# A change to a kernel

A Trainium2 kernel in raw Bass. Each change is traced through the code before it is run; then its result is given, and at the end why.

## The inputs

The reference program's inputs, by name, type and shape:

~~~text
x: float32 [1250, 1024]
src: int32 [40000]
dst: int32 [40000]
edge_type_8: int32 [40000]
L0_gnn_weight: float32 [8, 1024, 1024]
L0_gnn_root: float32 [1024, 1024]
L0_gnn_bias: float32 [1024]
L0_gnn_w_gate: float32 [2048, 1024]
L0_gnn_b_gate: float32 [1024]
L0_ffn_Wr: float32 [8, 1024]
L0_ffn_br: float32 [8]
L0_ffn_W1: float32 [8, 512, 1024]
L0_ffn_b1: float32 [8, 512]
L0_ffn_W2: float32 [8, 1024, 512]
L0_ffn_b2: float32 [8, 1024]
L0_ffn_gamma: float32 [1024]
L0_ffn_beta: float32 [1024]
~~~

## The kernel

This version passes the check below. Parts that the changes do not touch are left out, as marked.

~~~python
import itertools
from contextlib import ExitStack
import concourse.bass as bass
import concourse.mybir as mybir
from concourse.bass import IndirectOffsetOnAxis
F32 = mybir.dt.float32
F32R = mybir.dt.float32r
F16 = mybir.dt.float16
I32 = mybir.dt.int32
ALU = mybir.AluOpType
ACT = mybir.ActivationFunctionType
AX = mybir.AxisListType
P = 128
N, D, R, E, F = 1250, 1024, 8, 8, 512
# ... lines 15 to 28 left out
BLOCK_T = P
BLOCKS_T = (2 * N + E * (BLOCK_T - 1)) // BLOCK_T
TILES_T = BLOCKS_T
# ... lines 32 to 54 left out
def rows(m):
    return min(P, N - m * P)
def program(nc, x, src, dst, etype, wchunks, bias, b_gate, wr, br, b1, b2, gamma, beta, out):
    ctx = ExitStack()
    with ctx:
# ... lines 60 to 149 left out
        def hi_piece(act, c, s, q):
# ... lines 151 to 156 left out
            act.activation(w_hi[:, s, q * PIECE:(q + 1) * PIECE], raw_piece(c, q), ACT.Copy)\
# ... lines 158 to 179 left out
        with ExitStack() as stage:
# ... lines 181 to 250 left out
            def _(act):
                def hi_parts(m):
                    act.wait_ge(t_done, m + 1)
                    for q in range(2):
                        src_t = four(4 + 2 * (m % 2) + q, rows(m))
                        act.activation(xnT_hi[:, 4 * q:4 * q + 4, m * P:m * P + rows(m)], src_t, ACT.Copy)\
                            .then_inc(hi_done, 1)
                def evac(m):
# ... lines 259 to 261 left out
                    act.activation(stage_y[:rows(m), m % 4, :], bank[m % 4][:rows(m), :], ACT.Copy)\
# ... lines 263 to 378 left out
        with ExitStack() as stage:
# ... lines 380 to 479 left out
            def _(act):
                def chunk(c, s):
                    for m in range(TILES):
# ... lines 483 to 485 left out
                        act.activation(stage_y[:rows(m), t % 4, :], bank[t % 4][:rows(m), :], ACT.Copy)\
# ... lines 487 to 490 left out
                        if p is not None:
# ... lines 492 to 494 left out
                            act.activation(x_hi[:, p % 2, :], x_raw[:, p % 2, :], ACT.Copy).then_inc(x_hi_done, 1)
# ... lines 496 to 554 left out
            def _(v):
# ... lines 556 to 579 left out
                for t in range(TILES):
                    i = v.tensor_scalar(e_mask, e_tile, float(t), 0.0, ALU.is_equal, ALU.add,
                                        accum_out=e_totals[:, t:t + 1])
# ... lines 583 to 708 left out
                def read(n):
                    v.wait_ge(look_done, n + 1)
                    cols = look_cols(n)
                    for q, col in enumerate(cols):
                        at = bank[4 + q // 3][:, q % 3 * 2 * BUCKETS:(q % 3 + 1) * 2 * BUCKETS]
                        i = v.scalar_tensor_tensor(out=at, in0=two_f, scalar=e_bucket[:, col:col + 1], in1=at,
                                                   op0=ALU.is_equal, op1=ALU.mult, accum_out=e_count[:, col:col + 1])
# ... lines 716 to 835 left out
        with ExitStack() as stage:
# ... lines 837 to 877 left out
            def _(act):
                def lane_distance(g, k):
# ... lines 880 to 882 left out
                    act.activation(apart[:, k, :], lanes[:, :], ACT.Square, bias=sort_local[:, at:at + 1], scale=-1.0)\
                        .then_inc(apart_done, 1)
                def one_hot(g):
# ... lines 886 to 889 left out
                    act.activation(hot[:, g % 2, 0:n, :], apart[:, 0:n, :], ACT.Relu, bias=1.0, scale=-1.0).then_inc(hot_done, 1)
# ... lines 891 to 894 left out
                for i in range(PASSES):
                    for n, (g, j) in enumerate((g, j) for g in (2 * i, 2 * i + 1) for j in range(FIRST[g], FIRST[g + 1])):
                        b, k = j % SLOTS, j - FIRST[g]
                        if n == 1:
                            for u in ended_before(i):
                                if u >= 2 * TILES:
# ... lines 901 to 904 left out
                                    act.activation(zx_s[:rows(m), u % 2, :], bank[4 + u % 4][:rows(m), :], ACT.Copy)\
# ... lines 906 to 913 left out
                        act.activation(y_hi[:, j % 2, :], slot_of(b).bitcast(F32), ACT.Copy,
                                       scale=sort_recip[:, COLUMN[j]:COLUMN[j] + 1]).then_inc(hi_done, 1)
# ... lines 916 to 999 left out
        with ExitStack() as stage:
# ... lines 1001 to 1048 left out
            def _(act):
                def hi(m, done, out_sem, b):
                    act.wait_ge(done, m + 1)
                    for q in range(2):
                        act.activation(opT_hi[:, 4 * q:4 * q + 4, m * P:m * P + rows(m)], four(b + q, rows(m)), ACT.Copy)\
                            .then_inc(out_sem, 1)
                for s in range(-1, TILES + 2):
                    if s + 1 < TILES:
                        hi(s + 1, uT_done, uhi, 4)
                    if s == -1:
# ... lines 1059 to 1061 left out
                        act.activation(wr_hi[:, :, :], wr_raw[:, :, :], ACT.Copy).then_inc(wr_done, 1)
# ... lines 1063 to 1070 left out
                    if 0 <= s - 2 < TILES:
                        act.wait_ge(lg_done, s - 1)
                        act.activation(lgT[:, (s - 2) * P:(s - 2) * P + rows(s - 2)], bank[4][:E, 0:rows(s - 2)],
                                       ACT.Copy).then_inc(lg_out, 1)
# ... lines 1075 to 1079 left out
                act.activation(router[:, 0:TILES - 1, :].rearrange("p m e -> p (m e)"),
                               bank[0][:, 0:(TILES - 1) * E], ACT.Copy)
                act.activation(router[:rows(TILES - 1), TILES - 1, :],
                               bank[0][:rows(TILES - 1), (TILES - 1) * E:TILES * E], ACT.Copy)
# ... lines 1084 to 1201 left out
        expert_of = route_sb("expert_of", [P, BLOCKS_T], I32)
        par_of, need_of = route_sb("par_of", [P, BLOCKS_T], I32), route_sb("need_of", [P, BLOCKS_T], I32)
# ... lines 1204 to 1220 left out
        with ExitStack() as stage:
# ... lines 1222 to 1249 left out
            past = ssb("past", [P, BLOCKS_T, E - 1])
            used, last, turn = ssb("used", [P, E]), ssb("last", [P, E]), ssb("turn", [P, E])
            match, by_end, turn_i = ssb("match", [P, E, E]), ssb("by_end", [P, E, E]), ssb("turn_i", [P, BLOCKS_T], I32)
# ... lines 1253 to 1299 left out
            def _(v):
# ... lines 1301 to 1345 left out
                link(v.tensor_tensor(past[:, :, :], lane_f[:, 0:BLOCKS_T].unsqueeze(2).to_broadcast([P, BLOCKS_T, E - 1]),
                                     start[:, 1:E].unsqueeze(1).to_broadcast([P, BLOCKS_T, E - 1]), ALU.is_ge))
                link(v.reduce_sum(listed[:, 0:BLOCKS_T], past[:, :, :], axis=AX.X))
                v.tensor_copy(expert_of[:, :], listed[:, 0:BLOCKS_T])
# ... lines 1350 to 1389 left out
                link(v.tensor_scalar(last[:, :], block_end[:, :], block_end[:, E - 1:E], float(BLOCKS_T), ALU.is_ge, ALU.mult))
                link(v.memset(used[:, 0:2], 1.0))
                v.tensor_tensor(last[:, :], last[:, :], block_end[:, :], ALU.max)
                v.tensor_tensor(past[:, :, :], past[:, :, :], used[:, 0:E - 1].unsqueeze(1).to_broadcast([P, BLOCKS_T, E - 1]),
# ... lines 1394 to 1396 left out
                v.reduce_sum(listed[:, 0:BLOCKS_T], past[:, :, :], axis=AX.X)
                link(v.tensor_tensor(match[:, :, :], lane_f[:, 0:E].unsqueeze(2).to_broadcast([P, E, E]),
                                     turn[:, :].unsqueeze(1).to_broadcast([P, E, E]), ALU.is_equal))
                v.tensor_scalar(last[:, :], last[:, :], float(-BLOCKS_T), None, ALU.add)
                link(v.tensor_tensor(match[:, :, :], match[:, :, :], used[:, :].unsqueeze(1).to_broadcast([P, E, E]), ALU.mult))
                v.tensor_copy(turn_i[:, :], listed[:, 0:BLOCKS_T])
                v.tensor_scalar(need_of[:, :], listed[:, 0:BLOCKS_T], 1.0, None, ALU.add)
                v.tensor_tensor(by_end[:, :, :], match[:, :, :], last[:, :].unsqueeze(1).to_broadcast([P, E, E]), ALU.mult)
                link(v.tensor_tensor(match[:, :, :], match[:, :, :], lane_f[:, 0:E].unsqueeze(1).to_broadcast([P, E, E]), ALU.mult))
                v.tensor_scalar(par_of[:, :], turn_i[:, :], 1, None, ALU.bitwise_and)
                v.reduce_sum(turn[:, :], match[:, :, :], axis=AX.X)
                link(v.reduce_sum(last[:, :], by_end[:, :, :], axis=AX.X))
                v.tensor_scalar(row_of[:, :], turn[:, :], float(2 * P), None, ALU.mult)
                v.tensor_scalar(end_of[:, :], last[:, :], float(BLOCKS_T + 1), None, ALU.add)
                link(v.memset(route_w[:, :, :], 0.0))
                for k in range(2):
                    of = chosen[:, k * TILES:(k + 1) * TILES, :]
                    i = v.tensor_tensor(of, of, weight_of[:, k, :].unsqueeze(2).to_broadcast([P, TILES, E]), ALU.mult)
                link(i)
                link(v.tensor_tensor(rank[:, :, :], chosen[:, 0:TILES, :], chosen[:, TILES:COLS, :], ALU.add))
                link(v.tensor_copy(rounded[:, :, :], rank[:, :, :]))
                for k in range(2):
                    v.tensor_copy(route_w[:, :, B2_AT[k]:B2_AT[k] + E], rounded[:, :, :].bitcast(F32))
                v.tensor_tensor(route_w[:, :, B2_AT[2]:B2_AT[2] + E], rank[:, :, :], rounded[:, :, :].bitcast(F32), ALU.subtract)
                v.wait_ge(weight_done, 1)
                link(v.tensor_copy(slot_w[:, :], bank[3][:, 0:TILES_T]))
                link(v.tensor_tensor(slot_w[:, :], slot_w[:, :], bank[3][:, LISTS:LISTS + TILES_T], ALU.add))
        gamma_bc = t_s[:, 0, :]
        x1_shifted = sem("f_x1b")
        with ExitStack() as stage:
            def ssem(name):
                return stage.enter_context(nc.semaphore(name))
            def ssb(name, shape, dt=F32):
                return stage.enter_context(nc.sbuf_tensor(name, shape, dt))
            tT_hi, tT_lo = ssb("tT_hi", [P, KD, P], F32R), ssb("tT_lo", [P, KD, P], F32R)
            h_raw, hT_s = w_raw[:, 1, 0:F], w_raw[:, 1, F:2 * F].rearrange("p (f n) -> p f n", f=KF)
            hT_hi, hT_lo = ssb("hT_hi", [P, KF, P], F32R), ssb("hT_lo", [P, KF, P], F32R)
            o_s = ssb("o_s", [P, 2, D])
            b2_s = ssb("b2_s", [B2_K, D], F32R)
            rwT = ssb("rwT", [B2_K, 2, P], F32R)
            t_free = ssem("e_tfree")
            t_hi, t_lo, h_copied, th_done, relu_done, h_hi, h_lo = (
                ssem("e_thi"), ssem("e_tlo"), ssem("e_hcopy"), ssem("e_th"), ssem("e_relu"), ssem("e_hhi"), ssem("e_hlo"))
            s1_done, o_first, s2_done, o_read, o_added = (
                ssem("e_s1"), ssem("e_ofirst"), ssem("e_s2"), ssem("e_oread"), ssem("e_ostored"))
            w1_ready, w2_ready, const_in = ssem("e_w1"), ssem("e_w2"), ssem("e_const")
            b2_zero, b2_in, b2_hi, b2_ready = ssem("e_b2z"), ssem("e_b2in"), ssem("e_b2hi"), ssem("e_b2")
            rw_turned, rw_copied, rb_done, rb_added = ssem("e_rwt"), ssem("e_rwc"), ssem("e_rb"), ssem("e_rba")
            aggr_of, var_of, std_of = ssb("aggr_of", [P, TILES, 2]), ssb("var_of", [P, TILES]), ssb("std_of", [P, TILES])
            recip_of, w_of, rstd_of = ssb("recip_of", [P, TILES]), ssb("w_of", [P, TILES]), ssb("rstd_of", [P, TILES])
            var_ready, std_ready, centred, rstd_ready, scaled, stored = (
                ssem("f_var"), ssem("f_std"), ssem("f_cent"), ssem("f_rstd"), ssem("f_scaled"), ssem("f_stored"))
            o_got = landed + [ssem("f_o8"), ssem("f_o9")]
            GOT = [p + 16 * len(range(i, BLOCKS, SLOTS)) for i, p in enumerate(PLACED)] + [0, 0]
            TAIL_GROUPS = ((8, 10), (0, 3), (3, 6), (6, 8))
            TAIL_ORDER = [m for lo, hi in TAIL_GROUPS for m in range(lo, hi)]
            block = stage.enter_context(nc.Block())
            LAST = BLOCKS_T - 1
            LAST_TILES = range(*TAIL_GROUPS[0])
            y_ready = ssem("f_y")
            def sum_here(m):
                return ring[:, 0, 0, 0, (m - LAST_TILES[0]) * D:(m - LAST_TILES[0] + 1) * D][:rows(m), :].bitcast(F32)
            def x1_rows(m):
                return (t_s[:, 1, :] if m == LAST_TILES[0] else w_raw[:, 0, :])[:rows(m), :]
            @block.sync
            def _(sp):
                sp.wait_ge(b2_zero, 1)
                for at in B2_AT:
                    sp.dma_start(o_s[at:at + E, 0, :], b2).then_inc(b2_in, 16)
                for n in range(HALVES_E):
                    if n == 2:
                        for i in range(2):
                            sp.wait_ge(t_in[i], 16)
                    if 2 <= n < RING:
                        load_half(sp, n, n * P)
                    if n >= RING:
                        done = s2_done if n % 2 else s1_done
                        k = n // 2
                        if n % 2 == 0:
                            end = sp.value_load(end_of[0:1, k - 2:k - 1], min_val=1, max_val=BLOCKS_T + 1)
                            row = sp.value_load(row_of[0:1, k:k + 1], min_val=0, max_val=(HALVES_E - 2) * P)
                        sp.wait_ge(done, end)
                        load_half(sp, n, row + n % 2 * P)
                    sp.wait_ge(half_in[n % RING], 16 * (n // RING + 1))
                    sp.sem_inc(w2_ready if n % 2 else w1_ready)
                sp.wait_ge(t_free, BLOCKS_T)
                sp.dma_start(gamma_bc, gamma[0:1, :].to_broadcast([P, D])).then_inc(const_in, 16)
                sp.wait_ge(x1_shifted, 16 * TILES)
                for m in LAST_TILES:
                    sp.dma_start(x1_rows(m), out[m * P:m * P + rows(m), :]).then_inc(const_in, 16)
                sp.wait_ge(o_added, 16 * BLOCKS_T)
                for m in LAST_TILES:
                    sp.dma_start(sum_here(m), sum_dram[m * P:m * P + rows(m), :]).then_inc(o_got[m], 16)
                for n, m in enumerate(LAST_TILES):
                    sp.wait_ge(y_ready, n + 1)
                    sp.dma_start(out[m * P:m * P + rows(m), :], acc[:rows(m), m, :]).then_inc(const_in, 16)
                sp.wait_ge(const_in, 16 * (1 + 2 * len(LAST_TILES)))
            @block.gpsimd
            def _(pool):
                pool.memset(o_s[:, 0, :], 0.0).then_inc(b2_zero, 1)
                def gather(b):
                    pool.wait_ge(t_free, b - TOKEN_SLOTS + 1)
                    gather_tokens(pool, b)
                def scatter(b):
                    pool.wait_ge(o_read, 2 * b + 2)
                    if b >= 1:
                        pool.wait_ge(o_added, 16 * b)
                    pool.indirect_dma_start(sum_dram, IndirectOffsetOnAxis(ap=row_at[:, b:b + 1], axis=0), o_s[:, b % 2, :], None,
                                            compute_op=ALU.add).then_inc(o_added, 16)
                for b in range(BLOCKS_T):
                    if b < TILES:
                        pool.dma_start(out[b * P:b * P + rows(b), :], beta[0:1, :].to_broadcast([rows(b), D]),
                                       accum_op=ALU.add).then_inc(x1_shifted, 16)
                    if b + TOKEN_SLOTS < BLOCKS_T:
                        gather(b + TOKEN_SLOTS)
                    if b >= 1:
                        scatter(b - 1)
                scatter(LAST)
                pool.wait_ge(x1_shifted, 16 * TILES)
                pool.wait_ge(rb_added, 2 * TILES)
                pool.wait_ge(o_added, 16 * BLOCKS_T)
                for m in range(LAST_TILES[0]):
                    pool.dma_start(acc[:rows(m), m, :], sum_dram[m * P:m * P + rows(m), :], accum_op=ALU.add)\
                        .then_inc(o_got[m], 16)
                for m in range(LAST_TILES[0]):
                    pool.wait_ge(scaled, TAIL_ORDER.index(m) + 1)
                    pool.dma_start(out[m * P:m * P + rows(m), :], acc[:rows(m), m, :], accum_op=ALU.add).then_inc(stored, 16)
                pool.wait_ge(stored, 16 * LAST_TILES[0])
            @block.scalar
            def _(act):
                def token_hi(b):
                    act.wait_ge(t_free, b + 1)
                    if b >= 1:
                        act.wait_ge(s1_done, b + 1)
                    for q in range(2):
                        act.activation(tT_hi[:, 4 * q:4 * q + 4, :], four(2 + q, P), ACT.Copy).then_inc(t_hi, 1)
                def output(b):
                    if b >= 2:
                        act.wait_ge(o_added, 16 * (b - 1))
                    elif b == 0:
                        act.wait_ge(b2_ready, 1)
                    act.wait_ge(o_first, b + 1)
                    act.activation(o_s[:, b % 2, 0:HALF], bank[0], ACT.Copy, scale=slot_w[:, b:b + 1]).then_inc(o_read, 1)
                    act.wait_ge(s2_done, b + 2)
                    act.activation(o_s[:, b % 2, HALF:D], bank[1], ACT.Copy, scale=slot_w[:, b:b + 1]).then_inc(o_read, 1)
                def hidden(b):
                    act.wait_ge(b1_copied, b + 1)
                    act.wait_ge(th_done, b + 1)
                    if b >= 1:
                        act.wait_ge(h_lo, b)
                    for f in range(KF):
                        i = act.activation(hT_s[:, f, :], bank[5][:, f * P:(f + 1) * P], ACT.Relu,
                                           bias=b1_here[:, b % 2, f:f + 1])
                    i.then_inc(relu_done, 1)
                    act.wait_ge(relu_done, b + 1)
                    if b >= 1:
                        act.wait_ge(s2_done, b + 1)
                    act.activation(hT_hi[:, :, :], hT_s[:, :, :], ACT.Copy).then_inc(h_hi, 1)
                def bias_of(b):
                    e = act.value_load(expert_of[0:1, b:b + 1], min_val=0, max_val=E - 1)
                    act.activation(b1_here[:, b % 2, :], b1_sb[:, bass.ds(e, 1), :].rearrange("p o f -> p (o f)"), ACT.Copy)\
                        .then_inc(b1_copied, 1)
                def route_copy(m):
                    act.wait_ge(rw_turned, m + 1)
                    if m >= 2:
                        act.wait_ge(rb_done, 2 * (m - 1))
                    act.activation(rwT[:, m % 2, 0:rows(m)], bank[6][:B2_K, 0:rows(m)], ACT.Copy).then_inc(rw_copied, 1)
                token_hi(0)
                act.wait_ge(b2_in, 48)
                act.activation(b2_s[:, :], o_s[:B2_K, 0, :], ACT.Copy).then_inc(b2_hi, 1)
                for b in range(BLOCKS_T):
                    bias_of(b)
                    if b + 1 < BLOCKS_T:
                        token_hi(b + 1)
                    if b >= 1:
                        output(b - 1)
                    if b % 2 == 0 and b // 2 < TILES:
                        route_copy(b // 2)
                    hidden(b)
                output(LAST)
                for g, (lo, hi) in enumerate(TAIL_GROUPS):
                    act.wait_ge(var_ready, g + 1)
                    act.activation(std_of[:, lo:hi], var_of[:, lo:hi], ACT.Sqrt).then_inc(std_ready, 1)
                    act.wait_ge(rstd_ready, g + 1)
                    for m in range(lo, hi):
                        act.wait_ge(centred, TAIL_ORDER.index(m) + 1)
                        o = acc[:rows(m), m, :]
                        act.activation(o, o, ACT.Copy, scale=rstd_of[:rows(m), m:m + 1]).then_inc(scaled, 1)
            @block.vector
            def _(v):
                def token_lo(b):
                    for q in range(2):
                        v.wait_ge(t_hi, 2 * b + q + 1)
                        v.tensor_tensor(tT_lo[:, 4 * q:4 * q + 4, :], four(2 + q, P),
                                        tT_hi[:, 4 * q:4 * q + 4, :].bitcast(F32), ALU.subtract).then_inc(t_lo, 1)
                def hidden_rows(b):
                    v.wait_ge(s1_done, b + 2)
                    if b >= 1:
                        v.wait_ge(th_done, b)
                    v.tensor_copy(h_raw, bank[4]).then_inc(h_copied, 1)
                def hidden_lo(b):
                    v.wait_ge(h_hi, b + 1)
                    v.tensor_tensor(hT_lo[:, :, :], hT_s[:, :, :], hT_hi[:, :, :].bitcast(F32), ALU.subtract).then_inc(h_lo, 1)
                def route_add(h):
                    m, q = h // 2, h % 2
                    v.wait_ge(rb_done, h + 1)
                    at = acc[:rows(m), m, q * HALF:(q + 1) * HALF]
                    v.tensor_tensor(at, at, bank[7][:rows(m), :], ALU.add).then_inc(rb_added, 1)
                link = chained(v)
                v.memset(aggr_of[:, :, :], 0.0)
                token_lo(0)
                v.wait_ge(b2_hi, 1)
                at = slice(B2_AT[1], B2_AT[1] + E)
                v.tensor_tensor(b2_s[at, :], o_s[at, 0, :], b2_s[at, :].bitcast(F32), ALU.subtract).then_inc(b2_ready, 1)
                for b in range(BLOCKS_T):
                    hidden_rows(b)
                    if b + 1 < BLOCKS_T:
                        token_lo(b + 1)
                    if 1 <= b <= 2 * TILES:
                        route_add(b - 1)
                    hidden_lo(b)
                for g, (lo, hi) in enumerate(TAIL_GROUPS):
                    for m in range(lo, hi):
                        rm = rows(m)
                        v.wait_ge(o_got[m], GOT[m] + 16)
                        if m in LAST_TILES:
                            link(v.tensor_tensor(acc[:rm, m, :], acc[:rm, m, :], sum_here(m), ALU.add))
                        for q in range(2):
                            i = v.bn_stats(stats[:rm, m % 2, q, :], acc[:rm, m, q * HALF:(q + 1) * HALF])
                        link(i)
                        link(v.bn_aggr(aggr_of[:rm, m, :], stats[:rm, m % 2, :, :]))
                    if g == 0:
                        v.wait_ge(const_in, 16 * (1 + len(LAST_TILES)))
                    if g == 1:
                        for m in LAST_TILES:
                            v.wait_ge(scaled, TAIL_ORDER.index(m) + 1)
                            o = acc[:rows(m), m, :]
                            v.tensor_tensor(o, o, x1_rows(m), ALU.add).then_inc(y_ready, 1)
                    s, std, r, w = var_of[:, lo:hi], std_of[:, lo:hi], recip_of[:, lo:hi], w_of[:, lo:hi]
                    v.tensor_scalar(s, aggr_of[:, lo:hi, 1], EPS, None, ALU.add).then_inc(var_ready, 1)
                    for m in range(lo, hi):
                        o = acc[:rows(m), m, :]
                        v.scalar_tensor_tensor(out=o, in0=o, scalar=aggr_of[:rows(m), m, 0:1], in1=gamma_bc[:rows(m), :],
                                               op0=ALU.subtract, op1=ALU.mult).then_inc(centred, 1)
                    v.wait_ge(std_ready, g + 1)
                    link(v.reciprocal(r, std))
                    link(v.tensor_tensor(w, r, r, ALU.mult))
                    link(v.tensor_tensor(w, w, s, ALU.mult))
                    link(v.tensor_scalar(w, w, -0.5, 1.5, ALU.mult, ALU.add))
                    v.tensor_tensor(rstd_of[:, lo:hi], w, r, ALU.mult).then_inc(rstd_ready, 1)
            @block.tensor
            def _(pe):
                def token_tile(b):
                    pe.wait_ge(t_in[b % TOKEN_SLOTS], 16 * (b // TOKEN_SLOTS + 1))
                    if b >= 1:
                        pe.wait_ge(t_lo, 2 * b)
                    for k in range(KD):
                        i = transpose(pe, bank[2 + k // 4][:, (k % 4) * P:(k % 4 + 1) * P], token_slot(b)[:, k * P:(k + 1) * P])
                    i.then_inc(t_free, 1)
                def first(b, par, need):
                    pe.wait_ge(t_lo, 2 * b + 2)
                    if b >= 1:
                        pe.wait_ge(h_copied, b)
                    pe.wait_ge(w1_ready, need)
                    n = 0
                    for x_, k2 in ((tT_hi, 0), (tT_hi, 1), (tT_lo, 0)):
                        for k in range(KD):
                            w_ = ring[:, bass.ds(par, 1), 0, k2, k * F:(k + 1) * F].rearrange("p o n -> p (o n)")
                            i = pe.matmul(bank[4], x_[:, k, :], w_, start=(n == 0), stop=(n == 3 * KD - 1))
                            n += 1
                    i.then_inc(s1_done, 1)
# ... lines 1668 to 1705 left out
                for b in range(BLOCKS_T):
# ... lines 1707 to 1710 left out
                    if b + 1 < BLOCKS_T:
# ... lines 1712 to 1763 left out
~~~

## The check

Each version is built for the chip and then run in the instruction-level simulator with its race detector on. The run must end, and the outputs must be finite and agree with the reference within bounds. A version can fail by a data race, a semaphore race, a deadlock, NaN or inf, wrong values, a read of memory that it has not written, or a refusal by the build. The simulator fills memory that was never written with NaN and refuses most reads of bytes that still belong to an earlier tile.

## Change 1, to the kernel above

~~~diff
--- before.py
+++ after.py
@@ -1581,7 +1581,7 @@
                     for m in range(lo, hi):
                         act.wait_ge(centred, TAIL_ORDER.index(m) + 1)
                         o = acc[:rows(m), m, :]
-                        act.activation(o, o, ACT.Copy, scale=rstd_of[:rows(m), m:m + 1]).then_inc(scaled, 1)
+                        act.activation(o, o, ACT.Copy, scale=rstd_of[:rows(m), m:m + 1], accum_out=std_of[:rows(m), 0:1]).then_inc(scaled, 1)
             @block.vector
             def _(v):
                 def token_lo(b):
~~~

### Trace

1. One hunk, in the scalar engine's tail. The in-place `act.activation(o, o, ACT.Copy, scale=rstd_of[...])` gains `accum_out=std_of[:rows(m), 0:1]`. It touches column 0 of `std_of`, a float32 SBUF tensor of `[P, TILES]`. No bank, semaphore or shape changes. `scaled` is still incremented by the same call.

2. Operand legality. `std_of` comes from `ssb("std_of", [P, TILES])`, default `F32`, so the accumulator lands in fp32, one element per partition. `rows(m)` is 128 for m = 0..8 and 1250 - 1152 = 98 for m = 9. Input, output and accumulator all start at partition 0 with the same row count. The Trainium skill's page on ScalarE activation tables says the accumulator output adds the fp32 results along the free dimension, and that it works the same whichever table is read. Scale stays a `[rows, 1]` pointer operand. Nothing here gives a reason for refusal.

3. Who else uses `std_of`? The scalar engine writes `std_of[:, lo:hi]` with Sqrt, and the vector engine reads it in `v.reciprocal(r, std)`. The groups are (8,10), (0,3), (3,6), (6,8). Only group 1 covers column 0, so that group holds the danger.

4. First trip, g = 0. Sqrt writes columns 8:10. After `act.wait_ge(rstd_ready, 1)`, m = 8 writes column 0 on 128 rows and m = 9 on 98 rows. The reciprocal of this group reads 8:10, which are other bytes. Column 0 has not been written before m = 8. Would the accumulator read it first? The described sum is into the engine's accumulator, with `accum_out` as its output operand; no printed line asks for a read of the old memory. Even a junk sum would matter only if someone consumed it.

5. Group 1, start. Could a late group-0 sum overwrite the new square root in column 0? The scalar engine waits `var_ready` 2 before Sqrt on 0:3. The vector engine raises it only after `if g == 1`, where it waits `scaled` at 1 and at 2, for `TAIL_ORDER.index(8)` = 0 and `index(9)` = 1. Both activations have therefore signalled before Sqrt is released, and Sqrt also follows them on the scalar engine's FIFO queue. If the accumulator output were a separate last part of the activation, the FIFO would still place it before Sqrt. Column 0 then holds sqrt of `var_of[:, 0]`.

6. Group 1, the read. The vector engine waits `std_ready` 2, then reads 0:3 with the reciprocal. Could m = 0's sum hit column 0 before that read? The scalar engine waits `rstd_ready` 2, incremented by the final `tensor_tensor` to `rstd_of`. The reciprocal sits in `link(...)`, as do the three following operations, so the increment comes after the read finishes. The lines defining `chained` are left out, but its use orders the dependent values w and r, which the passing result needs. The sum for m = 0 comes after the read.

7. Group 1, writes against each other. m = 0, 1, 2 write column 0 in succession; `centred` 3, 4, 5 come from the vector engine and order nothing between them. These are writes after writes on one engine. The PSUM page states that the ScalarE queue is strict FIFO; the same-engine hazard the VectorE page measures is a read of a fresh result, and here nobody reads. The Trainium skill does not say how a write after a write is judged, so a small risk stays.

8. Middle and last trips. g = 2 takes Sqrt to 3:6 and reads 3:6; g = 3 uses 6:8. Sums for m = 3..7 go to column 0, disjoint from both, and group 1's reciprocal lies behind `rstd_ready` 2. After `scaled` reaches 10, no reader of column 0 remains. Nothing is copied from `std_of` to DRAM.

9. Output values and signals. `o` is still scaled by `rstd_of`. Its readers are the vector add with `x1_rows(m)` and the Pool `pool.dma_start(out..., accum_op=ALU.add)`, each behind `scaled` with the same counts 1..10. An increment that comes at the end of the call covers the write of `o`. No wait count moves, so no deadlock is introduced.

10. Weighing. The riskiest access is the sum into column 0 around group 1. It is closed in front by `v.wait_ge(scaled, TAIL_ORDER.index(m) + 1)` ahead of `var_ready`, and behind by `act.wait_ge(rstd_ready, g + 1)`. The residue is the unread repeated write on one FIFO engine and the exact handling of the accumulator output. The forecast is a pass, with a data race as the runner-up.

Verdict before the run: it passes the check (chance of passing: 77 in 100).

### Result

The version failed with a data race.

~~~text
RaceCondition: Single-core race (core 0)
WRITE(std_of) without proper synchronization with prior op WRITE(std_of) which is Activation instruction #1471, but this WRITE is only synchronized with Activation instructions through #1470.
Prior Instruction I-20469 : ACT Activation wait:S[f_cent]>=1 out=[dt.float32@acc_set+8192:[[10240, 128], [1, 1024]], dt.float32@std_of_set:[[10, 128], [1, 1]]] in=[dt.float32@acc_set+8192:[[10240, 128], [1, 1024]], 0, dt.float32@rstd_of_set+8:[[10, 128], [1, 1]], 0] func=ActivationFunctionType.Copy  update:S[f_scaled]++1
Current Instruction I-20471 : ACT Activation wait:S[f_cent]>=2 out=[dt.float32@acc_set+9216:[[10240, 98], [1, 1024]], dt.float32@std_of_set:[[10, 98], [1, 1]]] in=[dt.float32@acc_set+9216:[[10240, 98], [1, 1024]], 0, dt.float32@rstd_of_set+9:[[10, 98], [1, 1]], 0] func=ActivationFunctionType.Copy  update:S[f_scaled]++1
~~~

## Trying a fix

The message names two writes of `std_of`: I-20469, with `f_cent` >= 1 and 128 rows, is m = 8; I-20471, with `f_cent` >= 2 and 98 rows, is m = 9. Both come from the changed line, whose `accum_out=std_of[:rows(m), 0:1]` hits one column for every m. `centred` comes from the vector engine and waits for no earlier `scaled`, so nothing shows I-20469, Activation #1471, as complete; the known order ends at #1470. Step 7 named this unordered pair for group 1 and leaned on the FIFO queue. A repair must separate the sums or wait between them. Column m separates all ten and keeps each tile's sum, and `rstd_ready` already places each write behind the group's Sqrt and reciprocal.

~~~diff
--- before.py
+++ after.py
@@ -1582,5 +1582,5 @@
                         act.wait_ge(centred, TAIL_ORDER.index(m) + 1)
                         o = acc[:rows(m), m, :]
-                        act.activation(o, o, ACT.Copy, scale=rstd_of[:rows(m), m:m + 1], accum_out=std_of[:rows(m), 0:1]).then_inc(scaled, 1)
+                        act.activation(o, o, ACT.Copy, scale=rstd_of[:rows(m), m:m + 1], accum_out=std_of[:rows(m), m:m + 1]).then_inc(scaled, 1)
             @block.vector
             def _(v):
~~~

The ten sums now land in ten different columns, so no two of them meet. Each column m is also written by its group's Sqrt and read by the reciprocal; `std_ready`, the `link` chain and `rstd_ready` order both before the sum, and later groups use other columns. No semaphore count or space changes. The remaining risk is that the left-out `chained` orders the reciprocal less than supposed, or that the first race hid another; both look small. Chance of passing: 94 in 100.

The patched version passed the check.

The pass confirms that separate columns remove the reported race and that no second fault shows; the patched version was not run on a chip. The patch cures the fault and keeps every tile's sum, giving up only the shared column 0. The try's "waits for no earlier `scaled`" holds inside group 0, but `if g == 1` waits for `scaled` 1 and 2 before it raises `centred` 3. The try's claim that `link` orders the reciprocal before `rstd_ready` rests on the definition of `chained`, whose lines are left out; the pass agrees with it.

## Why change 1 failed

The deciding rule comes from the message: issue order on the Activation engine does not count as synchronization between two writes of the same bytes. Before the change each call wrote its own `acc[:rows(m), m, :]`, and Sqrt wrote disjoint columns of `std_of`.

For a chip, the printed code shows a dead value: after its last sum from group 0, column 0 is overwritten by Sqrt before group 1's reciprocal, its only reader. Either order of the two sums leaves the outputs alone; this was not run on a chip.

The trace in hindsight. Step 7 had the fact and dismissed it: `centred` 3, 4, 5 "come from the vector engine and order nothing between them", then "here nobody reads". It assumed that a strict FIFO queue and an unread value would satisfy a race detector, although the stated check fails a version by a data race and makes no exception for either.

Step 3 began the narrowing: "so that group holds the danger" weighs the sums against the square root and its reader, but not against each other. Step 4 had already written both m = 8 and m = 9 to column 0 and asked nothing about that pair, which is the one reported first. Step 5 leaned partly on FIFO as well; its `scaled` argument alone suffices.

Step 10 ranked the unordered write as a residue, though it occurs in every group: 1 + 2 + 2 + 1 = 6 neighbouring pairs. The patched version separates all of these pairs. The ordering that step 6 found, with the sum behind `rstd_ready`, holds, and the patched version rests on it in each group.

To carry over. When a looped instruction gains an output at a fixed address, trace the wait of the next trip back to the previous trip's completion. Under this checker, the scalar engine's queue order and an unread value do not excuse the repeated write.
